# Modelled-clock scheduling of the decoder pipeline's stage generators, with explicit stage dependencies in place of lock-step rounds

A Trainium2 kernel in raw Bass, reviewed for correctness before it was run.

## The reference

~~~python
import numpy as np
import jax
import jax.numpy as jnp
def _softmax(x, axis=-1):
    return jax.nn.softmax(x, axis=axis)
def _gelu(x):
    return jax.nn.gelu(x, approximate=True)
def _silu(x):
    return jax.nn.silu(x)
def _sigmoid(x):
    return jax.nn.sigmoid(x)
def _layernorm(x, axis=-1, eps=1e-05):
    m = jnp.mean(x, axis=axis, keepdims=True)
    v = jnp.var(x, axis=axis, keepdims=True)
    return (x - m) / jnp.sqrt(v + eps)
def _scatter_add(tgt, idx, src, axis=0):
    return tgt.at[idx].add(src)
def _segment_sum(src, seg, n):
    return jax.ops.segment_sum(src, seg, n)
kernel_name = 'mk_decoder_postln_d1_seqx_r4_b73005'
def setup_inputs(seed: int=0):
    np.random.seed(seed)
    _w = jnp.asarray
    def _rec_inputs():
        import jax
        import jax.numpy as jnp
        _rk = jax.random.key(seed)
        x = 7.22e-05 + 1 * jax.random.normal(jax.random.fold_in(_rk, 1), (8, 256, 256), jnp.float32)
        _lenS = 256 - jax.random.randint(jax.random.fold_in(_rk, 7), (8,), 0, max(1, 256 // 4) + 1, jnp.int32)
        _lenS2 = 77 - jax.random.randint(jax.random.fold_in(_rk, 8), (8,), 0, max(1, 77 // 4) + 1, jnp.int32)
        _ctx_1024P = jax.random.normal(jax.random.fold_in(_rk, 11), (8, 16, 256), jnp.float32)
        _ctx_1024c = jax.random.dirichlet(jax.random.fold_in(_rk, 511), 0.3 * jnp.ones((16,), jnp.float32), (8, 77))
        _ctx_1024t = jnp.einsum('bsk,bkd->bsd', _ctx_1024c, _ctx_1024P)
        _ctx_1024t = _ctx_1024t * jax.lax.rsqrt(jnp.mean(jnp.square(_ctx_1024t)) + 1e-12) * 0.953939
        ctx_1024 = 4.13588e-05 + 0.999923 * (_ctx_1024t + 0.3 * jax.random.normal(jax.random.fold_in(_rk, 611), (8, 77, 256), jnp.float32))
        _validS = jnp.arange(256)[None, :] < _lenS[:, None]
        _validS2 = jnp.arange(77)[None, :] < _lenS2[:, None]
        _causal = jnp.tril(jnp.ones((256, 256), dtype=bool))
        mask_1x1xSxS2_if1 = jnp.where(jnp.ones((1, 1, 256, 77), dtype=bool), 1, 0).astype(jnp.int32)
        return (x, ctx_1024, mask_1x1xSxS2_if1)
    x, ctx_1024, mask_1x1xSxS2_if1 = _rec_inputs()
    def _L0_attn_setup():
        import jax, jax.numpy as jnp
        import numpy as np
        HEADS = 4
        GATE_NORM = 16.0
        EPS = 1e-08
        def rmsnorm(x, w):
            return x * jax.lax.rsqrt(jnp.mean(jnp.square(x), axis=-1, keepdims=True) + EPS) * w
        def act_quant(x):
            scale = 127.0 / jnp.clip(jnp.max(jnp.abs(x), axis=-1, keepdims=True), 1e-05)
            return jnp.clip(jnp.round(x * scale), -128.0, 127.0) / scale
        def weight_quant(w):
            scale = 1.0 / jnp.clip(jnp.mean(jnp.abs(w)), 1e-05)
            return jnp.clip(jnp.round(w * scale), -1.0, 1.0) / scale
        def bitlinear(x, norm_w, w, b=None):
            xn = rmsnorm(x, norm_w)
            xq = xn + jax.lax.stop_gradient(act_quant(xn) - xn)
            wq = w + jax.lax.stop_gradient(weight_quant(w) - w)
            y = xq @ wq.T
            return y if b is None else y + b
        def split_heads(x):
            B, L, HD = x.shape
            return x.reshape(B, L, HEADS, HD // HEADS).transpose(0, 2, 1, 3)
        def gla_scan(q, k, v, gk):
            B, H, L, Dk = q.shape
            Dv = v.shape[-1]
            q = q * Dk ** (-0.5)
            def step(S, inp):
                qt, kt, vt, gt = inp
                S = jnp.exp(gt)[..., None] * S + kt[..., None] * vt[..., None, :]
                o = jnp.einsum('bhk,bhkv->bhv', qt, S)
                return (S, o)
            S0 = jnp.zeros((B, H, Dk, Dv), dtype=q.dtype)
            xs = tuple((t.transpose(2, 0, 1, 3) for t in (q, k, v, gk)))
            _, o = jax.lax.scan(step, S0, xs)
            return o.transpose(1, 2, 0, 3)
        key = jax.random.key(seed)
        ks = jax.random.split(key, 12)
        D, Dk, Dv, R = (256, 256, 512, 16)
        B, L = (2, 512)
        s = 0.02
        return {'hidden_states': jax.random.normal(ks[0], (B, L, D), jnp.float32), 'wq': jax.random.normal(ks[1], (Dk, D), jnp.float32) * s, 'nq': jnp.ones((D,), jnp.float32), 'wk': jax.random.normal(ks[2], (Dk, D), jnp.float32) * s, 'nk': jnp.ones((D,), jnp.float32), 'wv': jax.random.normal(ks[3], (Dv, D), jnp.float32) * s, 'nv': jnp.ones((D,), jnp.float32), 'wg': jax.random.normal(ks[4], (Dv, D), jnp.float32) * s, 'ng': jnp.ones((D,), jnp.float32), 'wgk1': jax.random.normal(ks[5], (R, D), jnp.float32) * s, 'ngk1': jnp.ones((D,), jnp.float32), 'wgk2': jax.random.normal(ks[6], (Dk, R), jnp.float32) * s, 'bgk2': jnp.zeros((Dk,), jnp.float32), 'ngk2': jnp.ones((R,), jnp.float32), 'wo': jax.random.normal(ks[7], (D, Dv), jnp.float32) * s, 'no': jnp.ones((Dv,), jnp.float32)}
    _L0_attn_all = _L0_attn_setup()
    _L0_attn_in = {k: v for k, v in _L0_attn_all.items() if k in ('wq', 'nq', 'wk', 'nk', 'wv', 'nv', 'wg', 'ng', 'wgk1', 'ngk1', 'wgk2', 'bgk2', 'ngk2', 'wo', 'no')}
    del _L0_attn_all
    def _L0_xattn_setup():
        import jax, jax.numpy as jnp
        import numpy as np
        D_MODEL = 256
        N_HEADS = 16
        D_K = D_MODEL // N_HEADS
        B, S = (4, 512)
        key = jax.random.key(seed)
        ks = jax.random.split(key, 12)
        sc = 1.0 / np.sqrt(D_MODEL)
        inp = {'query': jax.random.normal(ks[0], (B, S, D_MODEL), jnp.float32), 'key': jax.random.normal(ks[1], (B, S, D_MODEL), jnp.float32), 'value': jax.random.normal(ks[2], (B, S, D_MODEL), jnp.float32), 'mask': jnp.ones((1, 1, S, S), jnp.int32), 'W_q': jax.random.normal(ks[3], (D_MODEL, D_MODEL), jnp.float32) * sc, 'b_q': jnp.zeros((D_MODEL,), jnp.float32), 'W_k': jax.random.normal(ks[4], (D_MODEL, D_MODEL), jnp.float32) * sc, 'b_k': jnp.zeros((D_MODEL,), jnp.float32), 'W_v': jax.random.normal(ks[5], (D_MODEL, D_MODEL), jnp.float32) * sc, 'b_v': jnp.zeros((D_MODEL,), jnp.float32), 'W_o': jax.random.normal(ks[6], (D_MODEL, D_MODEL), jnp.float32) * sc, 'b_o': jnp.zeros((D_MODEL,), jnp.float32)}
        return inp
    _L0_xattn_all = _L0_xattn_setup()
    _L0_xattn_in = {k: v for k, v in _L0_xattn_all.items() if k in ('W_q', 'b_q', 'W_k', 'b_k', 'W_v', 'b_v', 'W_o', 'b_o')}
    del _L0_xattn_all
    def _L0_ffn_setup():
        import jax, jax.numpy as jnp
        import numpy as np
        DIM = 256
        INTER = 512
        E = 8
        TOPK = 2
        ROUTE_SCALE = 1.0
        def _mlp(x, w1, w2, w3):
            h = jax.nn.silu(x @ w1.T) * (x @ w3.T)
            return h @ w2.T
        key = jax.random.key(seed)
        ks = jax.random.split(key, 10)
        s_in = 0.02
        return {'x': jax.random.normal(ks[0], (4, 512, DIM), dtype=jnp.float32), 'gate_w': jax.random.normal(ks[1], (E, DIM), dtype=jnp.float32) * s_in, 'gate_bias': jax.random.normal(ks[2], (E,), dtype=jnp.float32) * 0.01, 'w1': jax.random.normal(ks[3], (E, INTER, DIM), dtype=jnp.float32) * s_in, 'w2': jax.random.normal(ks[4], (E, DIM, INTER), dtype=jnp.float32) * s_in, 'w3': jax.random.normal(ks[5], (E, INTER, DIM), dtype=jnp.float32) * s_in, 'sw1': jax.random.normal(ks[6], (INTER, DIM), dtype=jnp.float32) * s_in, 'sw2': jax.random.normal(ks[7], (DIM, INTER), dtype=jnp.float32) * s_in, 'sw3': jax.random.normal(ks[8], (INTER, DIM), dtype=jnp.float32) * s_in}
    _L0_ffn_all = _L0_ffn_setup()
    _L0_ffn_in = {k: v for k, v in _L0_ffn_all.items() if k in ('gate_w', 'gate_bias', 'w1', 'w2', 'w3', 'sw1', 'sw2', 'sw3')}
    del _L0_ffn_all
    return {'x': x, 'ctx_1024': ctx_1024, 'mask_1x1xSxS2_if1': mask_1x1xSxS2_if1, 'L0_attn_wq': _L0_attn_in['wq'], 'L0_attn_nq': _L0_attn_in['nq'], 'L0_attn_wk': _L0_attn_in['wk'], 'L0_attn_nk': _L0_attn_in['nk'], 'L0_attn_wv': _L0_attn_in['wv'], 'L0_attn_nv': _L0_attn_in['nv'], 'L0_attn_wg': _L0_attn_in['wg'], 'L0_attn_ng': _L0_attn_in['ng'], 'L0_attn_wgk1': _L0_attn_in['wgk1'], 'L0_attn_ngk1': _L0_attn_in['ngk1'], 'L0_attn_wgk2': _L0_attn_in['wgk2'], 'L0_attn_bgk2': _L0_attn_in['bgk2'], 'L0_attn_ngk2': _L0_attn_in['ngk2'], 'L0_attn_wo': _L0_attn_in['wo'], 'L0_attn_no': _L0_attn_in['no'], 'L0_xattn_W_q': _L0_xattn_in['W_q'], 'L0_xattn_b_q': _L0_xattn_in['b_q'], 'L0_xattn_W_k': _L0_xattn_in['W_k'], 'L0_xattn_b_k': _L0_xattn_in['b_k'], 'L0_xattn_W_v': _L0_xattn_in['W_v'], 'L0_xattn_b_v': _L0_xattn_in['b_v'], 'L0_xattn_W_o': _L0_xattn_in['W_o'], 'L0_xattn_b_o': _L0_xattn_in['b_o'], 'L0_ffn_gate_w': _L0_ffn_in['gate_w'], 'L0_ffn_gate_bias': _L0_ffn_in['gate_bias'], 'L0_ffn_w1': _L0_ffn_in['w1'], 'L0_ffn_w2': _L0_ffn_in['w2'], 'L0_ffn_w3': _L0_ffn_in['w3'], 'L0_ffn_sw1': _L0_ffn_in['sw1'], 'L0_ffn_sw2': _L0_ffn_in['sw2'], 'L0_ffn_sw3': _L0_ffn_in['sw3']}
def reference(x, ctx_1024, mask_1x1xSxS2_if1, L0_attn_wq, L0_attn_nq, L0_attn_wk, L0_attn_nk, L0_attn_wv, L0_attn_nv, L0_attn_wg, L0_attn_ng, L0_attn_wgk1, L0_attn_ngk1, L0_attn_wgk2, L0_attn_bgk2, L0_attn_ngk2, L0_attn_wo, L0_attn_no, L0_xattn_W_q, L0_xattn_b_q, L0_xattn_W_k, L0_xattn_b_k, L0_xattn_W_v, L0_xattn_b_v, L0_xattn_W_o, L0_xattn_b_o, L0_ffn_gate_w, L0_ffn_gate_bias, L0_ffn_w1, L0_ffn_w2, L0_ffn_w3, L0_ffn_sw1, L0_ffn_sw2, L0_ffn_sw3):
    import jax
    import jax.numpy as jnp
    def _L0_attn_ref(hidden_states, wq, nq, wk, nk, wv, nv, wg, ng, wgk1, ngk1, wgk2, bgk2, ngk2, wo, no):
        import jax, jax.numpy as jnp
        import numpy as np
        HEADS = 4
        GATE_NORM = 16.0
        EPS = 1e-08
        def rmsnorm(x, w):
            return x * jax.lax.rsqrt(jnp.mean(jnp.square(x), axis=-1, keepdims=True) + EPS) * w
        def act_quant(x):
            scale = 127.0 / jnp.clip(jnp.max(jnp.abs(x), axis=-1, keepdims=True), 1e-05)
            return jnp.clip(jnp.round(x * scale), -128.0, 127.0) / scale
        def weight_quant(w):
            scale = 1.0 / jnp.clip(jnp.mean(jnp.abs(w)), 1e-05)
            return jnp.clip(jnp.round(w * scale), -1.0, 1.0) / scale
        def bitlinear(x, norm_w, w, b=None):
            xn = rmsnorm(x, norm_w)
            xq = xn + jax.lax.stop_gradient(act_quant(xn) - xn)
            wq = w + jax.lax.stop_gradient(weight_quant(w) - w)
            y = xq @ wq.T
            return y if b is None else y + b
        def split_heads(x):
            B, L, HD = x.shape
            return x.reshape(B, L, HEADS, HD // HEADS).transpose(0, 2, 1, 3)
        def gla_scan(q, k, v, gk):
            B, H, L, Dk = q.shape
            Dv = v.shape[-1]
            q = q * Dk ** (-0.5)
            def step(S, inp):
                qt, kt, vt, gt = inp
                S = jnp.exp(gt)[..., None] * S + kt[..., None] * vt[..., None, :]
                o = jnp.einsum('bhk,bhkv->bhv', qt, S)
                return (S, o)
            S0 = jnp.zeros((B, H, Dk, Dv), dtype=q.dtype)
            xs = tuple((t.transpose(2, 0, 1, 3) for t in (q, k, v, gk)))
            _, o = jax.lax.scan(step, S0, xs)
            return o.transpose(1, 2, 0, 3)
        x = hidden_states
        q = split_heads(bitlinear(x, nq, wq))
        k = split_heads(bitlinear(x, nk, wk))
        v = split_heads(bitlinear(x, nv, wv))
        gk = bitlinear(bitlinear(x, ngk1, wgk1), ngk2, wgk2, bgk2)
        gk = split_heads(jax.nn.log_sigmoid(gk) / GATE_NORM)
        o = gla_scan(q, k, v, gk)
        B, H, L, Dvh = o.shape
        o = o.transpose(0, 2, 1, 3).reshape(B, L, H * Dvh)
        g = bitlinear(x, ng, wg)
        o = o * jax.nn.silu(g)
        return bitlinear(o, no, wo)
    def _L0_xattn_ref(query, key, value, mask, W_q, b_q, W_k, b_k, W_v, b_v, W_o, b_o):
        import jax, jax.numpy as jnp
        import numpy as np
        D_MODEL = 256
        N_HEADS = 16
        D_K = D_MODEL // N_HEADS
        B, S = (4, 512)
        b = query.shape[0]
        def proj(x, W, bias):
            y = jnp.einsum('bsd,ed->bse', x, W) + bias
            return y.reshape(b, -1, N_HEADS, D_K).transpose(0, 2, 1, 3)
        Q = proj(query, W_q, b_q)
        K = proj(key, W_k, b_k)
        V = proj(value, W_v, b_v)
        scores = jnp.einsum('bhqd,bhkd->bhqk', Q, K) / np.sqrt(D_K)
        scores = jnp.where(mask == 0, jnp.float32(-1000000000.0), scores)
        attn = jax.nn.softmax(scores, axis=-1)
        ctx = jnp.einsum('bhqk,bhkd->bhqd', attn, V)
        ctx = ctx.transpose(0, 2, 1, 3).reshape(b, -1, D_MODEL)
        return jnp.einsum('bsd,ed->bse', ctx, W_o) + b_o
    def _L0_ffn_ref(x, gate_w, gate_bias, w1, w2, w3, sw1, sw2, sw3):
        import jax, jax.numpy as jnp
        import numpy as np
        DIM = 256
        INTER = 512
        E = 8
        TOPK = 2
        ROUTE_SCALE = 1.0
        def _mlp(x, w1, w2, w3):
            h = jax.nn.silu(x @ w1.T) * (x @ w3.T)
            return h @ w2.T
        shape = x.shape
        xt = x.reshape(-1, DIM)
        T = xt.shape[0]
        logits = xt @ gate_w.T
        scores = jax.nn.softmax(logits.astype(jnp.float32), axis=-1)
        original_scores = scores
        biased = scores + gate_bias
        _, indices = jax.lax.top_k(biased, TOPK)
        weights = jnp.take_along_axis(original_scores, indices, axis=1)
        weights = (weights * ROUTE_SCALE).astype(x.dtype)
        combine = (jax.nn.one_hot(indices, E, dtype=weights.dtype) * weights[..., None]).sum(axis=1)
        y = jnp.zeros_like(xt)
        for e in range(E):
            y = y + _mlp(xt, w1[e], w2[e], w3[e]) * combine[:, e:e + 1]
        z = _mlp(xt, sw1, sw2, sw3)
        return (y + z).reshape(shape)
    x = _layernorm(x + _L0_attn_ref(x, L0_attn_wq, L0_attn_nq, L0_attn_wk, L0_attn_nk, L0_attn_wv, L0_attn_nv, L0_attn_wg, L0_attn_ng, L0_attn_wgk1, L0_attn_ngk1, L0_attn_wgk2, L0_attn_bgk2, L0_attn_ngk2, L0_attn_wo, L0_attn_no), axis=-1)
    x = _layernorm(x + _L0_xattn_ref(x, ctx_1024, ctx_1024, mask_1x1xSxS2_if1, L0_xattn_W_q, L0_xattn_b_q, L0_xattn_W_k, L0_xattn_b_k, L0_xattn_W_v, L0_xattn_b_v, L0_xattn_W_o, L0_xattn_b_o), axis=-1)
    x = _layernorm(x + _L0_ffn_ref(x, L0_ffn_gate_w, L0_ffn_gate_bias, L0_ffn_w1, L0_ffn_w2, L0_ffn_w3, L0_ffn_sw1, L0_ffn_sw2, L0_ffn_sw3), axis=-1)
    return x
_drawn_inputs = setup_inputs
def setup_inputs(seed=0):
    import zlib
    import numpy as np
    out = dict(_drawn_inputs(seed))
    spreads = {'L0_attn_nq': (1.0, 0.2),
     'L0_attn_nk': (1.0, 0.2),
     'L0_attn_nv': (1.0, 0.2),
     'L0_attn_ng': (1.0, 0.2),
     'L0_attn_ngk1': (1.0, 0.6),
     'L0_attn_bgk2': (0.0, 0.583),
     'L0_attn_ngk2': (1.0, 0.6),
     'L0_attn_no': (1.0, 0.2),
     'L0_xattn_b_q': (0.0, 0.373),
     'L0_xattn_b_k': (0.0, 2.0),
     'L0_xattn_b_v': (0.0, 0.1),
     'L0_xattn_b_o': (0.0, 0.1)}
    factors = {'L0_attn_wgk1': 8.0,
     'L0_attn_wgk2': 8.0,
     'L0_ffn_gate_w': 8.0,
     'L0_ffn_gate_bias': 8.0,
     'L0_ffn_w1': 8.0,
     'L0_ffn_w2': 8.0,
     'L0_ffn_w3': 8.0,
     'L0_ffn_sw1': 8.0,
     'L0_ffn_sw2': 8.0,
     'L0_ffn_sw3': 8.0}
    for name, (base, spread) in spreads.items():
        noise = np.random.default_rng([zlib.crc32(name.encode()), seed]).standard_normal(out[name].shape)
        drawn = base * np.exp(spread * noise) if base else spread * noise
        out[name] = jnp.asarray(drawn.astype(out[name].dtype))
    for name, factor in factors.items():
        out[name] = (out[name] * factor).astype(out[name].dtype)
    return out
~~~

## The kernel before

This version passed the check below.

Parts that the change does not touch are left out, as marked.

~~~python
import itertools
from contextlib import ExitStack
import numpy as np
import concourse.bass as bass
from concourse import mybir
F32 = mybir.dt.float32
BF16 = mybir.dt.bfloat16
I32 = mybir.dt.int32
ALU = mybir.AluOpType
ACT = mybir.ActivationFunctionType
AX = mybir.AxisListType
P = 128
ROUND = 12582912.0
LEVELS = [1, 2, 4, 8, 16, 32, 64]
class Lane:
    def __init__(self, sem):
        self.sem, self.count, self.queue, self.met = sem, 0, [], {}
    def wait(self, *marks):
        for m in marks:
            if m is None:
                continue
            sem, value = m
            if value > self.met.get(sem.num, 0):
                self.met[sem.num] = value
                self.queue.append(lambda e, sem=sem, value=value: e.wait_ge(sem, value))
    def do(self, make, after=(), signal=True):
        self.wait(*after)
        if not signal:
            self.queue.append(make)
            return None
        self.count += 1
        self.queue.append(lambda e: make(e).then_inc(self.sem, 1))
        return (self.sem, self.count)
    def dma(self, make, sem, after=()):
        self.wait(*after)
        self.queue.append(lambda e: make(e).then_inc(sem, 16))
    def last(self):
        return (self.sem, self.count) if self.count else None
class Ring:
    def __init__(self, bufs):
        self.bufs, self.marks, self.released = bufs, [()] * len(bufs), [-1] * len(bufs)
    def buf(self, i):
        return self.bufs[i % len(self.bufs)]
    def free(self, i):
        assert i < len(self.bufs) or self.released[i % len(self.bufs)] == i - len(self.bufs), "taken before its readers are known"
        return self.marks[i % len(self.bufs)]
    def release(self, i, *marks):
        self.marks[i % len(self.bufs)], self.released[i % len(self.bufs)] = marks, i
def decoder_layer(nc, t, out):
    B, L, D = t["x"].shape
    NT = L // P
    TILES = B * NT
    DC = D // P
    DV = t["wvT"].shape[1]
    VC = DV // P
    R = t["wgk1T"].shape[1]
    HEADS = 4
    DK = D // HEADS
    DVH = DV // HEADS
    S2 = t["ctxT"].shape[1] // B
    XH = 16
    XD = D // XH
    HB = XH // 4
    E, F = t["w1T"].shape[0], t["w1T"].shape[2]
    FC = F // P
    NORMS = 5
    JQ, JK, JV, JR, JG = range(NORMS)
    assert DK == 64 and NT == 2 and DC == 2 and HB * S2 <= 512
    with ExitStack() as ctx:
        def sb(name, shape, dt=F32):
            return ctx.enter_context(nc.sbuf_tensor(name, shape, dt))
        EARLY, LATE = 29696, 16256
        early = sb("early", [P, EARLY])
        late = sb("late", [P, LATE])
        place = {"attention": [early, 0], "weights": [early, 0], "prepare": [late, 0], "cross": [late, 0],
                 "experts": [late, 0], "final": [early, 0]}
        place["cross2"] = [late, 10432]
        place["masks"] = [early, EARLY - 8 * P]
        def carve(phase, shape, dt=F32):
            words = int(np.prod(shape[1:])) * {BF16: 2, mybir.dt.int8: 1}.get(dt, 4) // 4
            area, a = place[phase]
            place[phase][1] += words
            assert a + words <= area.shape[1] and phase, (phase, a + words)
            v = area[0:shape[0], a:a + words]
            v = v.bitcast(dt) if dt != F32 else v
            names = "abcd"[:len(shape) - 1]
            if len(shape) > 2:
                v = v.rearrange(f"p ({' '.join(names)}) -> p {' '.join(names)}", **dict(zip(names, shape[1:])))
            return v
        def sem(name):
            return ctx.enter_context(nc.semaphore(name))
        pe, act, dve, pool, sp = (Lane(sem(f"{n}_done")) for n in ("pe", "act", "dve", "pool", "sp"))
        loads = {}
        def load(dst, src, name, lane=None):
            if name not in loads:
                loads[name] = [sem(f"ld_{name}"), 0]
            loads[name][1] += 16
            (lane or sp).dma(lambda e: e.dma_start(dst, src), loads[name][0])
        def loaded(name):
            return tuple(loads[name])
        def bcast(ap, n):
            a = ap.unsqueeze(1)
            return a.to_broadcast([a.shape[0], n] + list(a.shape[2:]))
        banks = [ctx.enter_context(nc.psum_tensor(f"bank{i}", [P, 512], F32)) for i in range(8)]
        class Work:
            idle = [(n, ()) for n in range(4, 8)]
            def release(self, n, *marks):
                self.idle.append((n, marks))
        work = Work()
        def take():
            n, marks = work.idle.pop(0)
            return n, banks[n], marks
        def spare():
            return len(work.idle) > 1
        x = sb("x", [P, TILES, D])
        ident = sb("ident", [P, P])
        ident_bf = sb("ident_bf", [P, P], BF16)
        ones = sb("ones", [P, P])
        level_mask = carve("attention", [P, 6, P], mybir.dt.int8)
# ... lines 120 to 172 left out
        NTT = (2 * TILES * P + (P - 1) * E) // P
        xs = nc.dram_tensor("x_slots", (NTT * P, D), F32, kind="Internal").ap()
        ys = nc.dram_tensor("y_slots", (NTT * P, D), F32, kind="Internal").ap()
        zeros = sb("zeros", [P, D])
        cleared = sem("cleared")
        zero_ok = pool.do(lambda e: e.memset(zeros[:], 0.0))
        sp.dma(lambda e: e.dma_start(xs.rearrange("(k p) d -> p k d", p=P), bcast(zeros[:], NTT)), cleared, after=[zero_ok])
        ones_ok = dve.do(lambda e: e.memset(ones[:], 1.0))
        dve.do(lambda e: e.memset(w_sums[:], 0.0))
        sums_zero = dve.last()
        mask_ok = dve.do(lambda e: e.tensor_copy(level_mask[:], level_mask_raw), after=[loaded("masks")])
        act.do(lambda e: e.preload_act_table_set("natural_log_exp_and_others"), signal=False)
        ident_ok = act.do(lambda e: e.activation(ident_bf[:], ident[:], ACT.Copy), after=[loaded("const")])
        order = ["wqT", "wkT", "wvT", "wgk1T", "wgT", "woT"]
        def raw(name, buf):
            a, c, w = col[name]
            return buf[:, a:a + c * w]
        for j, n in enumerate(order):
            dve.do(lambda e, j=j, n=n: e.tensor_reduce(w_sums[:, j:j + 1], raw(n, w_raw), AX.X, ALU.add,
                                                       apply_absolute_value=True),
                   after=[loaded("w_bit"), sums_zero])
        sums = dve.do(lambda e: e.tensor_reduce(w_sums[0:R, 6:7], wgk2_raw[:], AX.X, ALU.add, apply_absolute_value=True))
        i, bank, free = take()
        total = pe.do(lambda e, bank=bank: e.matmul(bank[:, 0:7], ones[:], w_sums[:], start=True, stop=True),
                      after=[*free, sums, ones_ok])
        m = dve.do(lambda e, bank=bank: e.tensor_tensor(w_mean[:], bank[:, 0:7], inv_count[:], ALU.mult), after=[total, loaded("const")])
        work.release(i, m)
        m = dve.do(lambda e: e.tensor_scalar(w_mean[:], w_mean[:], 1e-5, None, ALU.max), after=[m])
        dve.do(lambda e: e.reciprocal(w_scale[:], w_mean[:]), after=[m])
        w_unit_ok = m = dve.do(lambda e: e.tensor_tensor(w_unit[:], w_mean[:], unit[:], ALU.mult))
        for j, n in enumerate(order + ["wgk2"]):
            src = wgk2_raw[:] if n == "wgk2" else raw(n, w_raw)
            tmp = wgk2_raw[:] if n == "wgk2" else raw(n, w_raw)
            dst = wgk2_int[:] if n == "wgk2" else raw(n, w_int)
            rows = R if n == "wgk2" else P
            s = w_scale[0:rows, j:j + 1]
            m1 = dve.do(lambda e, a=(tmp, src, s): e.tensor_scalar(a[0], a[1], a[2], 1.0, ALU.mult, ALU.min), after=[m])
            m1 = dve.do(lambda e, a=tmp: e.tensor_scalar(a, a, -1.0, ROUND, ALU.max, ALU.add), after=[m1])
            w_int_ok = dve.do(lambda e, a=(dst, tmp): e.tensor_scalar(a[0], a[1], ROUND, None, ALU.subtract), after=[m1])
        def w_chunk(name, c, a, b):
# ... lines 213 to 244 left out
        S = {}
        def A1(b):
            xb = x[:, b * NT:(b + 1) * NT, :].rearrange("p i d -> p (i d)")
            xn, st, xi, xT = xn_r.buf(b), st_r.buf(b), xi_r.buf(b), xT_r.buf(b)
# ... lines 249 to 422 left out
        def A2(b):
# ... lines 424 to 442 left out
            for lev, h in enumerate([0] + LEVELS):
                for c in range(DC):
# ... lines 445 to 461 left out
                    m_sc = (pe.sem, pe.count)
                    pe.queue.append(lambda e, last=last: last(e).then_inc(pe.sem, 1))
                    yield
                    if h < 32:
# ... lines 466 to 483 left out
                    T = gate[:, c, :] if h == 1 else tot[:, c, at_h:at_h + 2 * nb]
                    T = T.rearrange("p (n two) -> p n two", two=2)
# ... lines 486 to 518 left out
        def layer_norm(dst, src, st, ready):
# ... lines 520 to 525 left out
            return dve.do(lambda e: e.tensor_scalar(dst, src, st[:, 6:7], st[:, 9:10], ALU.subtract, ALU.mult), after=[m])
        def A3(b):
            readers = [None] * NT
            yield from abreast([A3_tile(b, i, readers) for i in range(NT)])
# ... lines 530 to 617 left out
        def X(b):
            xkb, xv, x1T, xq = (r.buf(b) for r in (xkb_r, xv_r, x1T_r, xq_r))
            NHC = XH // DC
            for c in range(DC):
                m_kb = pool.do(lambda e, c=c: e.tensor_tensor(xkb[:, c], bcast(xk[:, c, b * S2:(b + 1) * S2], NHC),
                                                              head_mask[:].unsqueeze(2).to_broadcast([P, NHC, S2]), ALU.mult), after=[m_xk, loaded("cross"), *xkb_r.free(b)])
            n, bank, free = take()
# ... lines 625 to 656 left out
        def X_tile(b, i, readers, m_q, m_kb, m_xv):
# ... lines 658 to 660 left out
                for c in range(DC):
                    for g_ in range(XH // DC // HB):
                        h0 = g_ * HB
                        hh = c * (XH // DC) + h0
                        n, bank, free = take()
                        m = pe.do(lambda e, c=c, i=i, h0=h0, bank=bank: e.matmul(bank[:, 0:HB * S2], xq[:, c, i * P:(i + 1) * P], xkb[:, c, h0:h0 + HB, :].rearrange("p h k -> p (h k)"), start=True, stop=True),
                                  after=[m_q, m_kb, *free])
                        if spare():
# ... lines 669 to 676 left out
                m = m_k
                m = dve.do(lambda e, mx=mx, sc=sc: e.tensor_reduce(mx[:], sc[:], AX.X, ALU.max), after=[m, *mx_r.free(u)])
                m = pool.do(lambda e, sc=sc, mx=mx: e.tensor_tensor(sc[:], sc[:], mx[:].unsqueeze(2).to_broadcast([P, XH, S2]), ALU.subtract), after=[m])
                yield
                m_e = act.do(lambda e, sc=sc: e.activation(sc[:], sc[:], ACT.Exp), after=[m])
                for half_ in range(2):
# ... lines 683 to 696 left out
                    for h in range(XH // 2):
                        m = pe.do(lambda e, h=h, bank=bank, pT=pT, h0=h0: e.matmul(bank[:, h * (XD + 1):(h + 1) * (XD + 1)], pT[:, h, :], xv[:, h0 + h, :], start=True, stop=True), after=[m_p, m_xv, *free], signal=h == XH // 2 - 1)
                    pT_r.release(n_pT, m)
                    m_av = m
# ... lines 701 to 705 left out
                    m_co = dve.do(lambda e, mxh=mxh, ov=ov, h0=h0: e.tensor_tensor(co[:, h0 * XD:(h0 + XH // 2) * XD].rearrange("p (h d) -> p h d", d=XD), ov[:, :, 0:XD],
                                                                                mxh.unsqueeze(2).to_broadcast([P, XH // 2, XD]), ALU.mult), after=[m, *co_r.free(u)])
                    work.release(n, m_co)
                    yield
                mx_r.release(u, m_co)
                n, bank, free = take()
                for c in range(DC):
                    m = pe.do(lambda e, c=c, bank=bank, co=co: e.transpose(bank[:, c * P:(c + 1) * P], co[:, c * P:(c + 1) * P], ident[:]), after=[m_co, *free], signal=c == DC - 1)
                co_r.release(u, m)
                if spare():
                    yield
                mc = act.do(lambda e, bank=bank, coT=coT: e.activation(coT[:], bank[:, 0:DC * P].rearrange("p (c t) -> p c t", c=DC), ACT.Copy), after=[m, *coT_r.free(u)])
                work.release(n, mc)
                yield
                n, bank, free = take()
                for c in range(DC):
                    m = pe.do(lambda e, c=c, bank=bank, coT=coT: e.matmul(bank[:, 0:D], coT[:, c, :], xw_T["xWoT"][:, c, :], start=c == 0, stop=c == DC - 1), after=[mc, *free], signal=c == DC - 1)
                coT_r.release(u, m)
                m_xr = pool.do(lambda e, u=u, xr=xr: e.tensor_tensor(xr[:], x[:, u, :], xbo[:], ALU.add), after=[*S[b]["x1"], loaded("cross"), *xr_r.free(u)])
                if spare():
                    yield
                m = dve.do(lambda e, xr=xr, bank=bank: e.tensor_tensor(xr[:], bank[:, 0:D], xr[:], ALU.add), after=[m, m_xr])
                work.release(n, m)
                m = yield from layer_norm(x[:, u, :], xr[:], st[:, 0:12], m)
                xr_r.release(u, m)
                stx_r.release(u, m)
                readers[i] = (m_scores, m_av, m)
        turns = {}
        def weave(stages):
            live = [[name, g, 0] for name, g in stages]
            while live:
                it = min(live, key=lambda v: (v[2] + 1) / turns.get(v[0], 40))
                it[2] += 1
                if next(it[1], "end") == "end":
                    turns[it[0]] = it[2]
                    live.remove(it)
        gateT = sb("gateT", [P, DC, E])
        gate_b = sb("gate_b", [P, E])
        load(gateT[:], t["gateT"].rearrange("(c p) e -> p c e", p=P), "router")
        load(gate_b[:], t["gate_bias"].partition_broadcast(P), "router")
        lg = sb("lg", [P, TILES, E])
        lg_max = sb("lg_max", [P, TILES])
        x2T_r = ring("x2T", [P, DC, L], 1)
        def Rt(b):
            x2T = x2T_r.buf(b)
            n, bank, free = take()
            for c in range(DC):
                for i in range(NT):
                    m = pe.do(lambda e, c=c, i=i, b=b, bank=bank: e.transpose(bank[:, c * L + i * P:c * L + (i + 1) * P], x[:, b * NT + i, c * P:(c + 1) * P], ident[:]),
                              after=[*S[b]["x2"], *free], signal=c * i == 1)
            if spare():
                yield
            bv = bank[:].rearrange("p (c l) -> p c l", c=DC)
            mc = act.do(lambda e, bv=bv, x2T=x2T: e.activation(x2T[:], bv, ACT.Copy), after=[m, *x2T_r.free(b)])
            work.release(n, mc)
            yield
            n, bank, free = take()
            for i in range(NT):
                for d in range(DC):
                    m = pe.do(lambda e, i=i, d=d, x2T=x2T, bank=bank: e.matmul(bank[:, i * E:(i + 1) * E], x2T[:, d, i * P:(i + 1) * P], gateT[:, d, :], start=d == 0, stop=d == DC - 1),
                              after=[mc, loaded("router"), *free], signal=i * d == 1)
            x2T_r.release(b, m)
            if spare():
                yield
            scores = bank[:, 0:NT * E].rearrange("p (i n) -> p i n", i=NT)
            lgb, mxb = lg[:, b * NT:(b + 1) * NT, :], lg_max[:, b * NT:(b + 1) * NT]
            m = dve.do(lambda e: e.tensor_reduce(mxb, scores, AX.X, ALU.max), after=[m])
            m = dve.do(lambda e: e.tensor_tensor(lgb, scores, mxb.unsqueeze(2).to_broadcast([P, NT, E]), ALU.subtract), after=[m])
            work.release(n, m)
            S["router"] = (act.do(lambda e: e.activation(lgb, lgb, ACT.Exp), after=[m]),)
        CW = DC * F
        WX = 3 * 2 * CW
        w_area = carve("weights", [P, (3 * (E + 1) + 2) * CW])
        w_bf = w_area.bitcast(BF16)
        HI, LO = 0, CW
        def w_part(number, k, part, a, n):
            return w_bf[:, bass.ds(number * WX + k * 2 * CW + part + a, n)]
        split = {}
        def W(_):
            sp.wait(*early_over)
            sources = [t["sw1T"], t["sw3T"], t["sw2T"]] + [t[w][ex] for ex in range(E) for w in ("w1T", "w3T", "w2T")]
            raw_w = [w_area[:, (q + 2) * CW:(q + 3) * CW] for q in range(len(sources))]
            for q, src in enumerate(sources):
                load(raw_w[q].rearrange("p (c n) -> p c n", c=src.shape[0] // P), src.rearrange("(c p) n -> p c n", p=P), f"weights{q}")
            done = []
            for q in range(len(sources)):
                hi, lo = (w_bf[:, q * 2 * CW + part:q * 2 * CW + part + CW] for part in (HI, LO))
                m = act.do(lambda e, q=q, hi=hi: e.activation(hi, raw_w[q], ACT.Copy), after=[loaded(f"weights{q}"), *early_over, *done[max(0, q - 2):q - 1]])
                m = (dve if q % 2 else pool).do(lambda e, q=q, hi=hi, lo=lo: e.tensor_tensor(lo, raw_w[q], hi, ALU.subtract), after=[m])
                done.append(m)
                split.setdefault(q // 3, []).append(m)
                yield
        for step in range(B + 3):
            stages = [(name, stage(step - late_by)) for name, stage, late_by in (("R", Rt, 4), ("X", X, 3), ("A3", A3, 2), ("A2", A2, 1), ("A1", A1, 0))
                      if 0 <= step - late_by < B]
            if step == B + 2:
                early_over = [lane.last() for lane in (pe, act, dve, pool)]
                stages.append(("W", W(0)))
            weave(stages)
        late_over = [lane.last() for lane in (pe, act, dve, pool)]
        for _ in Rt(B - 1):
            pass
        lower = carve("experts", [P, E, E])
        cm = carve("experts", [P, TILES, E, E])
        bi, first, second, sel, incl, incl2, pos = (carve("experts", [P, TILES, E]) for _ in range(7))
        rt = carve("experts", [P, TILES])
        nt8, nt8b, n8 = (carve("experts", [P, E]) for _ in range(3))
        before = carve("experts", [P, P])
        tile_no = carve("experts", [P, NTT])
        tile_cmp = carve("experts", [P, NTT, E])
        tile_e = carve("experts", [P, NTT])
        tile_ex = sb("tile_ex", [P, NTT], I32)
        posf = [carve("experts", [P, TILES]) for _ in range(2)]
        slot = [sb(f"slot{k}", [P, TILES], I32) for k in range(2)]
        weight = [sb(f"weight{k}", [P, TILES]) for k in range(2)]
        for lane in (act, dve, pool, sp):
            lane.wait(*late_over)
        load(lower, t["lower"].rearrange("a b -> (a b)").partition_broadcast(P).rearrange("p (a b) -> p a b", a=E), "routing")
        load(before, t["before"], "routing")
        load(tile_no, t["tile_no"].partition_broadcast(P), "routing")
        def running_sum(a, b, n, ready):
            m, d = ready, 1
            while d < n:
                dve.do(lambda e, a=a, b=b, d=d: e.tensor_copy(b[:, 0:d], a[:, 0:d]), after=[m])
                m = dve.do(lambda e, a=a, b=b, d=d: e.tensor_tensor(b[:, d:], a[:, d:], a[:, 0:n - d], ALU.add), after=[m])
                a, b, d = b, a, 2 * d
            return a, m
        scattered = sem("scattered")
        def route():
            rb = rt.unsqueeze(2).to_broadcast([P, TILES, E])
            m = dve.do(lambda e: e.tensor_reduce(rt, lg[:], AX.X, ALU.add), after=S["router"])
# ... lines 837 to 861 left out
            n, bank, free = take()
            pe.do(lambda e, bank=bank: e.matmul(bank[:, 0:P], before, flat(sel), start=True, stop=True), after=[m_sel, *free, loaded("routing")], signal=False)
            m_cnt = pe.do(lambda e, bank=bank: e.matmul(bank[:, P:2 * P], ones[:], flat(sel), start=True, stop=True))
            pre, tot_t = bank[:, 0:P].rearrange("p (i n) -> p i n", i=TILES), bank[:, P:2 * P].rearrange("p (i n) -> p i n", i=TILES)
            m = dve.do(lambda e: e.tensor_copy(incl, tot_t), after=[m_cnt])
# ... lines 867 to 876 left out
            yield
            ends, m1 = running_sum(nt8, nt8b, E, m1)
            m2 = dve.do(lambda e: e.tensor_tensor(tile_cmp, tile_no.unsqueeze(2).to_broadcast([P, NTT, E]), bcast(ends, NTT), ALU.is_ge), after=[m1, loaded("routing")])
            yield
            m2 = dve.do(lambda e: e.tensor_reduce(tile_e, tile_cmp, AX.X, ALU.add), after=[m2])
            yield
            m2 = dve.do(lambda e: e.tensor_scalar(tile_e, tile_e, E - 1.0, None, ALU.min), after=[m2])
            yield
            m_ex = dve.do(lambda e: e.tensor_copy(tile_ex[:], tile_e), after=[m2])
            m = dve.do(lambda e: e.tensor_tensor(n8, ends, n8, ALU.subtract), after=[m1])
            yield
            m = dve.do(lambda e: e.tensor_scalar(n8, n8, float(P), None, ALU.mult), after=[m])
# ... lines 889 to 906 left out
            for i in range(TILES):
                for k in range(2):
                    pool.dma(lambda e, i=i, k=k: e.indirect_dma_start(xs, bass.IndirectOffsetOnAxis(slot[k][:, i:i + 1], 0), x[:, i, :], None), scattered,
                             after=[m_slot, (cleared, 16), *S[i // NT]["x2"]])
            S["scattered"] = m_ex, m_wgt
        CH = 256
# ... lines 913 to 916 left out
        h_r = ring("h", [P, F], phase="experts")
        hh_r = ring("hh", [P, FC, CH], 2, BF16, phase="experts")
        hl_r = ring("hl", [P, FC, CH], 2, BF16, phase="experts")
        hb = Ring(banks[0:4])
        hb_before = level_banks.marks[0] + level_banks.marks[1]
        act.do(lambda e: e.preload_act_table_set("silu_and_others"), signal=False)
        def two_parts(n, bank, hi, lo, ready, hi_free, lo_free):
# ... lines 924 to 926 left out
            work.release(n, ml)
            return ml
        x_parts = {}
        def shared_x(job):
            n, bank, free = take()
            for c in range(DC):
                for i in range(CH // P):
                    m = pe.do(lambda e, c=c, i=i: e.transpose(bank[:, c * CH + i * P:c * CH + (i + 1) * P], x[:, job * (CH // P) + i, c * P:(c + 1) * P], ident[:]),
                              after=[*free], signal=c == DC - 1 and i == CH // P - 1)
            x_parts[job] = two_parts(n, bank, xch_r.buf(job), xcl_r.buf(job), m, xch_r.free(job), xcl_r.free(job))
        def shared_h(job, f):
            fj = job * FC + f
            sil, h, hh, hl = sil_r.buf(fj), h_r.buf(fj), hh_r.buf(job), hl_r.buf(job)
            got = []
            for k in range(2):
# ... lines 942 to 944 left out
                for pi, (part, xx) in enumerate([(HI, xch_r.buf(job)), (HI, xcl_r.buf(job)), (LO, xch_r.buf(job))]):
                    for d in range(DC):
                        m = pe.do(lambda e, bank=bank, part=part, xx=xx, d=d, k=k, pi=pi: e.matmul(
                            bank[:, 0:CH], w_part(0, k, part, d * F + f * P, P), xx[:, d, :], start=pi == 0 and d == 0, stop=pi == 2 and d == DC - 1),
                            signal=pi == 2 and d == DC - 1)
                got.append((n, bank, m))
            sil, h = sil[:, 0:CH], h[:, 0:CH]
            m = act.do(lambda e, bank=got[0][1]: e.activation(sil, bank[:, 0:CH], ACT.Silu), after=[got[0][2], *sil_r.free(fj)])
# ... lines 953 to 958 left out
            h_r.release(fj, m_l)
            if f == FC - 1:
                xch_r.release(job, got[1][2])
                xcl_r.release(job, got[1][2])
            return m_l
        def shared_y(job, ready):
            hh, hl = hh_r.buf(job), hl_r.buf(job)
            for i in range(CH // P):
                u = job * (CH // P) + i
                n, bank, free = take()
                for pi, (hx, w) in enumerate([(hh, HI), (hh, LO), (hl, HI)]):
                    for f in range(FC):
                        m = pe.do(lambda e, bank=bank, hx=hx, w=w, f=f, i=i, pi=pi: e.matmul(bank[:, 0:D], hx[:, f, i * P:(i + 1) * P], w_part(0, 2, w, f * D, D),
                                  start=pi == 0 and f == 0, stop=pi == 2 and f == FC - 1), after=[ready, *free], signal=pi == 2 and f == FC - 1)
                my = dve.do(lambda e, bank=bank, u=u: e.tensor_tensor(acc[:, u, :], bank[:, 0:D], x[:, u, :], ALU.add), after=[m])
                work.release(n, my)
            hh_r.release(job, m)
            hl_r.release(job, m)
            return my
        JOBS = TILES * P // CH
        def shared():
            ready = None
            shared_x(0)
            for job in range(JOBS):
                if job + 1 < JOBS:
                    shared_x(job + 1)
                for f in range(FC):
                    m = shared_h(job, f)
                    yield
                    if f == 0 and job:
                        shared_y(job - 1, ready)
                        yield
                ready = m
            S["acc"] = shared_y(JOBS - 1, ready)
        turns["route"] = 5 * JOBS * FC
        turns["shared"] = JOBS * FC
        weave([("route", route()), ("shared", shared())])
        m_ex, m_wgt = S["scattered"]
        m_acc = S["acc"]
        XTN = 4
        xt_r = ring("xt", [P, D], XTN, phase="experts")
        xt_sem = [sem(f"xt{k}") for k in range(XTN)]
        xth_r = ring("xth", [P, DC, P], 2, BF16, phase="experts")
        xtl_r = ring("xtl", [P, DC, P], 2, BF16, phase="experts")
        th_r = ring("th", [P, F], 2, BF16, phase="experts")
        tl_r = ring("tl", [P, F], 2, BF16, phase="experts")
        hT_r = ring("hT", [P, 2, FC, P], 2, BF16, phase="experts")
        yt_r = ring("yt", [P, D], 2, phase="experts")
        yt_sem = [sem(f"yt{k}") for k in range(2)]
        marks = {}
        def tile_load(k):
            sp.dma(lambda e: e.dma_start(xt_r.buf(k), xs[k * P:(k + 1) * P, :]), xt_sem[k % XTN], after=[(scattered, 16 * 2 * TILES), *xt_r.free(k)])
        def tile_x(k):
            xt, xh, xl = xt_r.buf(k), xth_r.buf(k), xtl_r.buf(k)
            n, bank, free = take()
            for c in range(DC):
                m = pe.do(lambda e, c=c: e.transpose(bank[:, c * P:(c + 1) * P], xt[:, c * P:(c + 1) * P], ident[:]), after=[(xt_sem[k % XTN], 16 * (k // XTN + 1)), *free], signal=c == DC - 1)
            xt_r.release(k, m)
            ml = two_parts(n, bank, xh, xl, m, xth_r.free(k), xtl_r.free(k))
            marks[k] = {"x": ml}
        def tile_h(k):
            xh, xl, th, tl, sil, h = (*(r.buf(k) for r in (xth_r, xtl_r, th_r, tl_r)), *(r.buf(JOBS * FC + k) for r in (sil_r, h_r)))
            got = []
            pe.wait(m_ex, marks[k]["x"], *[m for p in split.values() for m in p])
            value = {}
            pe.queue.append(lambda e, k=k: value.__setitem__("e", e.value_load(tile_ex[0:1, k:k + 1], min_val=0, max_val=E - 1)))
            marks[k]["e"] = value
            for q in range(2):
                n = 2 * (JOBS * FC + k) + q
                bank = hb.buf(n)
                for pi, (xx, w) in enumerate([(xh, HI), (xh, LO), (xl, HI)]):
                    for d in range(DC):
                        m = pe.do(lambda e, bank=bank, w=w, xx=xx, d=d, q=q, pi=pi: e.matmul(
                            bank[:], xx[:, d, :], w_part(value["e"] + 1, q, w, d * F, F), start=pi == 0 and d == 0, stop=pi == 2 and d == DC - 1),
                            after=[*hb.free(n)], signal=pi == 2 and d == DC - 1)
                got.append((n, bank, m))
            xth_r.release(k, m)
            xtl_r.release(k, m)
            m = act.do(lambda e, bank=got[0][1]: e.activation(sil, bank[:], ACT.Silu), after=[got[0][2], *sil_r.free(JOBS * FC + k)])
            hb.release(got[0][0], m)
            m = dve.do(lambda e, bank=got[1][1]: e.tensor_tensor(h, sil, bank[:], ALU.mult), after=[m, got[1][2], *h_r.free(JOBS * FC + k)])
            hb.release(got[1][0], m)
            sil_r.release(JOBS * FC + k, m)
            m_h = act.do(lambda e: e.activation(th, h, ACT.Copy), after=[m, *th_r.free(k)])
            m_l = pool.do(lambda e: e.tensor_tensor(tl, h, th, ALU.subtract), after=[m_h, *tl_r.free(k)])
            h_r.release(JOBS * FC + k, m_l)
            marks[k]["h"] = m_l
        def tile_turn(k):
# ... lines 1047 to 1049 left out
            for q, part in enumerate((th, tl)):
                for f in range(FC):
                    m = pe.do(lambda e, q=q, f=f, part=part: e.transpose(tb[:, (q * FC + f) * P:(q * FC + f + 1) * P], part[:, f * P:(f + 1) * P], ident_bf[:]),
                              after=[marks[k]["h"], *free], signal=q * FC + f == 2 * FC - 1)
            th_r.release(k, m)
            tl_r.release(k, m)
            tv = tb.rearrange("p (q f t) -> p q f t", q=2, f=FC)
            m = dve.do(lambda e: e.tensor_copy(hT, tv), after=[m, *hT_r.free(k)])
            work.release(n, m)
            marks[k]["hT"] = m
        def tile_y(k):
            hT, yt, value = hT_r.buf(k), yt_r.buf(k), marks[k]["e"]
            n, bank, free = take()
            for pi, (q, w) in enumerate([(0, HI), (0, LO), (1, HI)]):
                for f in range(FC):
                    m = pe.do(lambda e, q=q, w=w, f=f, pi=pi: e.matmul(bank[:, 0:D], hT[:, q, f, :], w_part(value["e"] + 1, 2, w, f * D, D),
                              start=pi == 0 and f == 0, stop=pi == 2 and f == FC - 1), after=[marks[k]["hT"], *free], signal=pi == 2 and f == FC - 1)
            hT_r.release(k, m)
            m = act.do(lambda e: e.activation(yt, bank[:, 0:D], ACT.Copy), after=[m, *yt_r.free(k)])
            work.release(n, m)
            sp.dma(lambda e: e.dma_start(ys[k * P:(k + 1) * P, :], yt), yt_sem[k % 2], after=[m])
            yt_r.release(k, (yt_sem[k % 2], 16 * (k // 2 + 1)))
        for k in range(XTN - 1):
# ... lines 1073 to 1085 left out
        YAN = 8
        ya_r = ring("ya", [P, 2, D], YAN, phase="final")
        ya_sem = [sem(f"ya{k}") for k in range(YAN)]
        pool.wait(pe.last())
        y_stored = [(yt_sem[k], 16 * ((NTT - k + 1) // 2)) for k in range(2)]
        stores = sem("stores")
        stf_r = ring("stf", [P, 12], 4)
        def finish(u):
            ya, st = ya_r.buf(u), stf_r.buf(u)
            for k in range(2):
                pool.dma(lambda e, k=k: e.indirect_dma_start(ya[:, k, :], None, ys, bass.IndirectOffsetOnAxis(slot[k][:, u:u + 1], 0)), ya_sem[u % YAN],
                         after=[*y_stored, *ya_r.free(u)])
            yield
# ... lines 1099 to 1102 left out
            m = yield from layer_norm(acc[:, u, :], acc[:, u, :], st[:], m)
            sp.dma(lambda e: e.dma_start(out[u * P:(u + 1) * P, :], acc[:, u, :]), stores, after=[m])
            stf_r.release(u, m)
        for u in range(0, TILES, 4):
            for _ in abreast([finish(u + v) for v in range(4)]):
                pass
        sp.wait((stores, 16 * TILES))
        block = ctx.enter_context(nc.Block())
        for name, lane in (("tensor", pe), ("scalar", act), ("vector", dve), ("gpsimd", pool), ("sync", sp)):
            def emit(e, lane=lane):
                for make in lane.queue:
                    make(e)
            {"tensor": block.tensor, "scalar": block.scalar, "vector": block.vector, "gpsimd": block.gpsimd, "sync": block.sync}[name](emit)
def kernel(**inputs):
# ... lines 1117 to 1120 left out
    B, L, D = a["x"].shape
    DV = a["L0_attn_wv"].shape[0]
    R = a["L0_attn_wgk1"].shape[0]
    HEADS = 4
    f32 = np.float32
    T = lambda w: np.swapaxes(w, -1, -2)
# ... lines 1127 to 1153 left out
    for name, v in laid.items():
        v = np.ascontiguousarray(v)
        arrays[f"in_{name}"] = v
        handles[name] = nc.dram_tensor(f"in_{name}", v.shape, mb.dt.from_np(v.dtype), kind="ExternalInput").ap()
    out = nc.dram_tensor("out", (B * L, D), mb.dt.float32, kind="ExternalOutput").ap()
# ... lines 1159 to 1162 left out
~~~

## The change

The kernel emits its attention, cross-attention, router and weight-splitting stages as generators, whose interleaving fixes each engine's instruction order. This version gives every engine lane a rough clock with a fixed cost per instruction, and always advances the live stage whose last step ends earliest in that model. Lock-step rounds over the batch give way to a table of stages, each stating how many trips of the others must be finished first. A stage can therefore start as soon as its inputs and buffers allow, and the weight loading and the last router trip join the same schedule.

~~~diff
--- before.py
+++ after.py
@@ -10,27 +10,34 @@
 ACT = mybir.ActivationFunctionType
 AX = mybir.AxisListType
 P = 128
 ROUND = 12582912.0
+HOP_US = 0.1
 LEVELS = [1, 2, 4, 8, 16, 32, 64]
 class Lane:
-    def __init__(self, sem):
+    ends = {}
+    latest = 0.0
+    def __init__(self, sem, us):
         self.sem, self.count, self.queue, self.met = sem, 0, [], {}
+        self.us, self.clock = us, 0.0
     def wait(self, *marks):
         for m in marks:
             if m is None:
                 continue
             sem, value = m
+            self.clock = max(self.clock, Lane.ends.get((sem.num, value), 0.0))
             if value > self.met.get(sem.num, 0):
                 self.met[sem.num] = value
                 self.queue.append(lambda e, sem=sem, value=value: e.wait_ge(sem, value))
-    def do(self, make, after=(), signal=True):
+    def do(self, make, after=(), signal=True, us=None):
         self.wait(*after)
+        self.clock += us or self.us
         if not signal:
             self.queue.append(make)
             return None
         self.count += 1
         self.queue.append(lambda e: make(e).then_inc(self.sem, 1))
+        Lane.ends[self.sem.num, self.count] = Lane.latest = self.clock + HOP_US
         return (self.sem, self.count)
     def dma(self, make, sem, after=()):
         self.wait(*after)
         self.queue.append(lambda e: make(e).then_inc(sem, 16))
@@ -88,9 +95,10 @@
                 v = v.rearrange(f"p ({' '.join(names)}) -> p {' '.join(names)}", **dict(zip(names, shape[1:])))
             return v
         def sem(name):
             return ctx.enter_context(nc.semaphore(name))
-        pe, act, dve, pool, sp = (Lane(sem(f"{n}_done")) for n in ("pe", "act", "dve", "pool", "sp"))
+        pe, act, dve, pool, sp = (Lane(sem(f"{n}_done"), us) for n, us in (("pe", 0.2), ("act", 0.35), ("dve", 0.28), ("pool", 1.2), ("sp", 0.1)))
+        Lane.ends.clear()
         loads = {}
         def load(dst, src, name, lane=None):
             if name not in loads:
                 loads[name] = [sem(f"ld_{name}"), 0]
@@ -729,17 +737,25 @@
                 m = yield from layer_norm(x[:, u, :], xr[:], st[:, 0:12], m)
                 xr_r.release(u, m)
                 stx_r.release(u, m)
                 readers[i] = (m_scores, m_av, m)
-        turns = {}
+        done = {}
         def weave(stages):
-            live = [[name, g, 0] for name, g in stages]
-            while live:
-                it = min(live, key=lambda v: (v[2] + 1) / turns.get(v[0], 40))
-                it[2] += 1
-                if next(it[1], "end") == "end":
-                    turns[it[0]] = it[2]
-                    live.remove(it)
+            done.update({name: 0 for name in stages})
+            live, end = {}, dict.fromkeys(stages, 0.0)
+            while True:
+                for name, (stage, count, needs) in stages.items():
+                    b = done[name]
+                    if name not in live and b < count and all(done[n] >= c for n, c in needs(b).items()):
+                        live[name] = [stage(b), max([end[name]] + [end[n] for n in needs(b) if n in end])]
+                if not live:
+                    return
+                name = min(live, key=lambda n: live[n][1])
+                if next(live[name][0], "end") == "end":
+                    end[name] = live.pop(name)[1]
+                    done[name] += 1
+                else:
+                    live[name][1] = Lane.latest
         gateT = sb("gateT", [P, DC, E])
         gate_b = sb("gate_b", [P, E])
         load(gateT[:], t["gateT"].rearrange("(c p) e -> p c e", p=P), "router")
         load(gate_b[:], t["gate_bias"].partition_broadcast(P), "router")
@@ -781,8 +797,9 @@
         def w_part(number, k, part, a, n):
             return w_bf[:, bass.ds(number * WX + k * 2 * CW + part + a, n)]
         split = {}
         def W(_):
+            early_over = [lane.last() for lane in (pe, act, dve, pool)]
             sp.wait(*early_over)
             sources = [t["sw1T"], t["sw3T"], t["sw2T"]] + [t[w][ex] for ex in range(E) for w in ("w1T", "w3T", "w2T")]
             raw_w = [w_area[:, (q + 2) * CW:(q + 3) * CW] for q in range(len(sources))]
             for q, src in enumerate(sources):
@@ -794,18 +811,17 @@
                 m = (dve if q % 2 else pool).do(lambda e, q=q, hi=hi, lo=lo: e.tensor_tensor(lo, raw_w[q], hi, ALU.subtract), after=[m])
                 done.append(m)
                 split.setdefault(q // 3, []).append(m)
                 yield
-        for step in range(B + 3):
-            stages = [(name, stage(step - late_by)) for name, stage, late_by in (("R", Rt, 4), ("X", X, 3), ("A3", A3, 2), ("A2", A2, 1), ("A1", A1, 0))
-                      if 0 <= step - late_by < B]
-            if step == B + 2:
-                early_over = [lane.last() for lane in (pe, act, dve, pool)]
-                stages.append(("W", W(0)))
-            weave(stages)
+        weave({
+            "R": (Rt, B, lambda b: {"X": b + 1}),
+            "X": (X, B, lambda b: {"A3": b + 1}),
+            "A3": (A3, B, lambda b: {"A2": b + 1}),
+            "A2": (A2, B, lambda b: {"A1": b + 1, "A3": b - 1}),
+            "A1": (A1, B, lambda b: {"A2": b - 1, "A3": b - 2}),
+            "W": (W, 1, lambda b: {"A3": B}),
+        })
         late_over = [lane.last() for lane in (pe, act, dve, pool)]
-        for _ in Rt(B - 1):
-            pass
         lower = carve("experts", [P, E, E])
         cm = carve("experts", [P, TILES, E, E])
         bi, first, second, sel, incl, incl2, pos = (carve("experts", [P, TILES, E]) for _ in range(7))
         rt = carve("experts", [P, TILES])
@@ -989,11 +1005,9 @@
                         shared_y(job - 1, ready)
                         yield
                 ready = m
             S["acc"] = shared_y(JOBS - 1, ready)
-        turns["route"] = 5 * JOBS * FC
-        turns["shared"] = JOBS * FC
-        weave([("route", route()), ("shared", shared())])
+        weave({"route": (lambda _: route(), 1, lambda _: {}), "shared": (lambda _: shared(), 1, lambda _: {})})
         m_ex, m_wgt = S["scattered"]
         m_acc = S["acc"]
         XTN = 4
         xt_r = ring("xt", [P, D], XTN, phase="experts")
~~~

## The check

The check is the build for the chip, then a run in the instruction-level simulator with its race detector on. The run must end, and the outputs must be finite and agree with the reference within bounds. The ways it can end:

A. it passes
B. a data race: two accesses to the same memory (SBUF, PSUM or DRAM) that nothing orders, a PSUM bank conflict among them
C. a semaphore race: a wait that different increments can meet, or an increment or clear that is not ordered with a wait and can change what the wait sees
D. deadlock or hang: instructions wait on each other for ever, whether the build finds the cycle, the simulator stops, or the run times out
E. NaN or inf turns up in an output or on the way
F. wrong values: finite, but they differ from the reference by more than the check allows
G. a read of memory that was never written or still holds another tile's data, or an access out of bounds
H. the build refuses the kernel: no space, an operand or instruction that the hardware rules do not allow, or a check of the builder such as low-precision accumulation
I. the chip stops the program with an error

## The review, before the run

The arithmetic is untouched. What changes is the order in which instructions enter the five queues, so the questions are whether every order is still carried by marks, and whether build-time bookkeeping holds under the new interleaving.

**Deadlock.** A stage waits only on marks already emitted, so emission order is a topological order of all waits. The manual `m_sc = (pe.sem, pe.count)` is followed at once by its `pe.queue.append`, with no yield between. The stage table has no cycle: A1(0), A2(0) and A3(0) open in turn, A1(2) needs A2(0), and A2(2) needs A1(2) and A3(0). `weave` returns only when nothing is live and nothing can start.

**Ring reuse across stages.** `free` asserts that the previous user has been released.
- The old rounds ran A1(s), A2(s-1), A3(s-2) together.
- `"A1": ... {"A2": b - 1, "A3": b - 2}` means A2(b-2) and A3(b-3) are finished when A1(b) starts.
- `"A2": ... "A3": b - 1` means A3(b-2) is finished when A2(b) starts.
- These equal the old bounds, so two buffers for A1 to A2 and A2 to A3, and three for A1 to A3, still suffice.

A3 may now run more than one trip ahead of X. The visible link from A3 to X is `x`, which has a slice per tile, and `S[b]["x1"]`. X takes `xkb`, `xv`, `x1T` and `xq` itself. `x2T_r` has one buffer, but R trips are sequential.

**Work banks.** There are four. In the stages of the first `weave`, visible yields while holding one sit behind `if spare()`, so at least two are idle at each such switch. A conditional yield that is skipped changes the alternation of the two X tiles. `pT_r`, indexed by an `n_pT` whose definition is not shown, could object if one tile overtakes the other. That would be an assertion during the build.

**Early area.** W overwrites attention memory. `early_over` is now computed inside W, and a generator body runs only at its first `next`, after `{"A3": B}` holds. That implies all A1 and A2 trips are finished. SP waits on it before the loads, ACT before each `hi`, and DVE or Pool through ACT's mark. Unsignalled PE work of a suspended X or R may be outstanding, but X(B-1) already overlapped W before, so it does not use this area. The split of source q overwrites raw q-2, covered by `done[max(0, q - 2):q - 1]`. W's `done` is local and does not touch weave's dictionary.

**Late area.** `late_over` is taken after the whole weave, R(B-1) included. ACT, DVE, Pool and SP wait on it before the expert buffers are written.

**Router and shared expert.** `shared_x` transposes `x` without naming `x2`. PE has already waited on every `S[b]["x2"]` in Rt, which still precedes it in the queue. `S["router"]` belongs to the last trip, and ACT runs in order. The silu table preload still follows every Exp of the first `weave`.

**Route with shared.** Visible code holds at most one bank on each side, and `hb` is separate. `S["scattered"]` and `S["acc"]` are both set before `weave` returns.

**Semaphores.** Increments are the same as before, with one incrementing lane per engine semaphore. `met` skips only waits that queue already passed. Each `weights{q}` load has its own semaphore.

**The clock.** `Lane.ends` and `Lane.latest` feed only the choice of the next generator. DMA marks and the manual PE mark default to time 0, which may misjudge timing but drops no wait. `Lane.latest` is not reset between builds, but many `do` calls refresh it before the first weave.

**Numerics, indices, layouts.** No operand or accumulation group changes. Groups of different stages lie in different banks.

Least trust: hidden A1, A2, A3 and `pT_r` code, where a missing wait could have been covered by another stage's wait, or a ring index could depend on the alternation.

A 0.78, B 0.07, C 0.01, D 0.02, E 0.01, F 0.02, G 0.02, H 0.07, I 0.00

Forecast: A.

## The result

The version passed the check.

## Which parts matter

Each of these was run through the same check:

- the change without its part at lines 23 to 28 (from `if value > self.met.get(sem.num, 0):`) of the kernel before: passed the check

## Why

The change alters the order in which the generators append instructions to the five queues, and with it the marks held by `early_over` and `late_over`. A wait is still a semaphore and value queued on the lane before the instruction that needs it, unless that lane has already waited for as much. An instruction that names no mark, as the transposes in `shared_x` name none for `x`, leans on an earlier wait of its lane. The version passed, so the orders chosen by the new `weave` produced no race, hang or wrong value in the check.

**The clock.** `self.clock`, `Lane.ends` and `Lane.latest` are read only to choose the next generator. The test that adds a wait is still `if value > self.met.get(sem.num, 0):`, which does not look at the clock. The run with the part at lines 23 to 28 left out supports this. Read from the code, without the two lines that advance it the clock stays at 0.0 and every recorded end is `HOP_US`. `min` then meets ties and takes the first live entry, so a trip mostly runs to its end before another stage moves. That is a very different order, and it passed too. The modelled times are therefore not needed for correctness.

**Rings.** `"A1": (A1, B, lambda b: {"A2": b - 1, "A3": b - 2})` starts A1(b) only when A2(b-2) and A3(b-3) are finished. `"A2"` with `"A3": b - 1` requires A3(b-2). These are the limits that the old rounds gave. A looser entry could let a trip take a buffer whose reader is not yet recorded. `Ring.free` would then stop the build with "taken before its readers are known" (not run; ring depths of those stages are not visible).

**The early area.** W loads weights over attention memory. `early_over = [lane.last() for lane in (pe, act, dve, pool)]` now stands inside the generator, whose body does not run before its first `next`. `"W": (W, 1, lambda b: {"A3": B})` delays that until every A3 trip has been emitted, and so every A1 and A2 trip. `sp.wait(*early_over)` then orders the loads after the attention readers. Had the marks been taken outside, before `weave`, the loads would have been ordered only after the setup and could have overwritten live data (not run).

**The late area.** `late_over` is taken after the whole `weave`, which now includes the last router trip. ACT, DVE, Pool and SP wait on it before the expert buffers are used. Taken before that `weave`, it would have missed X's readers (not run).

**Work banks.** There are four. Where the taking and the release are both visible, a yield while holding one of them is guarded by `if spare():`, true only with more than one idle, so the next stage can take one. `work.release(n, ...)` passes the reader's mark to the next holder through `free`. A bank thus changes hands in order, whichever stage takes it.

**No cycle of waits.** `do` returns a mark only once its instruction is queued, so a wait on such a mark points to something emitted earlier; the change does not alter how the DMA counts are written. The manual mark `m_sc = (pe.sem, pe.count)` is followed at once by its increment, before the `yield`. A `yield` between the two would have let another stage append PE work with its own increment in between (not run).

**What stays open.** No run removes an entry of the stage table, moves `early_over`, or drops the second `weave` call's form. The bodies of A1, A2 and A3 are mostly not visible. The two passing runs show that these hold in their two orders, not by what margin.

## On a chip

The `us` constants only pick a queue order, so real instruction times that differ should cost time rather than correctness, which rests on the code. The PSUM page says that two engines in one bank and quadrant at once raise an error on trn2; here, for the four work banks, the marks handed on by `work.release` stand against that, and no chip run is shown.

## The review in hindsight

The forecast was right. The step that decided it was separating order from ordering: "`Lane.ends` and `Lane.latest` feed only the choice of the next generator", together with "A stage waits only on marks already emitted". The run of the change without its part at lines 23 to 28 agrees with the first of these.

The arithmetic on the stage table, which found that the new bounds "equal the old bounds", answered the ring question with numbers for A1 to A3, as far as that can be done without the hidden ring depths. The observation that a generator body runs only at its first `next` closed the early area. The remaining doubt was put on hidden code and on `pT_r`; the pass shows that no assertion fired there, in either order. No real flaw stands out.

## What to carry to other kernels

When a change replaces the scheduler of a hand-synchronised kernel, first separate what picks an instruction's place in its queue from what makes it wait; here the kernel passed under the modelled clock and also with the clock's advance removed. Then compare each new stage condition with the overlap the old schedule allowed, trip by trip, since buffer counts may have been sized for that overlap, and look for old limits that have no entry any more, as between A3 and X here. Check also where marks such as `lane.last()` are taken, because inside a generator they are read when its body reaches them (in W at its first step), not when the table is built.
